# A change to a kernel

A Trainium2 kernel in raw Bass. Each change is traced through the code before it is run; then its result is given, and at the end why.

## The inputs

From the reference program:

~~~python
kernel_name = 'mk_adj_preln_d1_adj_r2_a1c786'
_drawn_inputs = setup_inputs
def setup_inputs(seed: int=0):
    np.random.seed(seed)
    _w = jnp.asarray
    def _rec_inputs():
        import jax
        import jax.numpy as jnp
        _gk = jax.random.key(seed)
        x = -0.0005207 + 1.001 * jax.random.normal(jax.random.fold_in(_gk, 1), (8, 1024, 64), jnp.float32)
        _a = jax.random.bernoulli(jax.random.fold_in(_gk, 2), 0.0078125, (8, 1024, 1024))
        adj = _a.astype(jnp.int32)
        return (x, adj)
    x, adj = _rec_inputs()
    def _L0_gnn_setup():
        import jax, jax.numpy as jnp
        import numpy as np
        B, M, D, H, NBT = (128, 128, 64, 8, 5)
        NEG_SLOPE = 0.2
        key = jax.random.key(seed)
        ks = jax.random.split(key, 10)
        s = 1.0 / np.sqrt(D)
        sp = 1.0 / np.sqrt(D * H)
        return {'atom_embeddings': jax.random.normal(ks[0], (B, M, D), dtype=jnp.float32), 'edges': jax.random.randint(ks[1], (B, M, M), 0, NBT, dtype=jnp.int32), 'Wq': jax.random.normal(ks[2], (D, D * H), dtype=jnp.float32) * s, 'bq': jnp.zeros((D * H,), dtype=jnp.float32), 'Wk': jax.random.normal(ks[3], (D, D * H), dtype=jnp.float32) * s, 'bk': jnp.zeros((D * H,), dtype=jnp.float32), 'Wv': jax.random.normal(ks[4], (D, D * H), dtype=jnp.float32) * s, 'bv': jnp.zeros((D * H,), dtype=jnp.float32), 'edge_bias': jax.random.normal(ks[5], (NBT, H), dtype=jnp.float32) * 0.1, 'Wp': jax.random.normal(ks[6], (D * H, D), dtype=jnp.float32) * sp, 'bp': jnp.zeros((D,), dtype=jnp.float32)}
    _L0_gnn_all = _L0_gnn_setup()
    _L0_gnn_in = {k: v for k, v in _L0_gnn_all.items() if k in ('Wq', 'bq', 'Wk', 'bk', 'Wv', 'bv', 'edge_bias', 'Wp', 'bp')}
    del _L0_gnn_all
    return {'x': x, 'adj': adj, 'L0_gnn_Wq': _L0_gnn_in['Wq'], 'L0_gnn_bq': _L0_gnn_in['bq'], 'L0_gnn_Wk': _L0_gnn_in['Wk'], 'L0_gnn_bk': _L0_gnn_in['bk'], 'L0_gnn_Wv': _L0_gnn_in['Wv'], 'L0_gnn_bv': _L0_gnn_in['bv'], 'L0_gnn_edge_bias': _L0_gnn_in['edge_bias'], 'L0_gnn_Wp': _L0_gnn_in['Wp'], 'L0_gnn_bp': _L0_gnn_in['bp']}
def setup_inputs(seed=0):
    import zlib
    import numpy as np
    out = dict(_drawn_inputs(seed))
    spreads = {'L0_gnn_bq': (0.0, 0.8),
     'L0_gnn_bk': (0.0, 0.8),
     'L0_gnn_bv': (0.0, 0.1),
     'L0_gnn_bp': (0.0, 0.1)}
    factors = {'L0_gnn_edge_bias': 6.929}
    for name, (base, spread) in spreads.items():
        noise = np.random.default_rng([zlib.crc32(name.encode()), seed]).standard_normal(out[name].shape)
        drawn = base * np.exp(spread * noise) if base else spread * noise
        out[name] = jnp.asarray(drawn.astype(out[name].dtype))
    for name, factor in factors.items():
        out[name] = (out[name] * factor).astype(out[name].dtype)
    return out
~~~

## The kernel

This version passes the check below. Parts that the changes do not touch are left out, as marked.

~~~python
from contextlib import ExitStack
import concourse.bass as bass
from concourse import mybir
ALU = mybir.AluOpType
ACT = mybir.ActivationFunctionType
AX_X = mybir.AxisListType.X
F32 = mybir.dt.float32
F32R = mybir.dt.float32r
BF16 = mybir.dt.bfloat16
I32 = mybir.dt.int32
P = 128
NEG = -(2.0 ** 100)
LEAST = -3.0e38
LEAST_KEPT = -(2.0 ** 90)
EPS = 1e-5
def preln_graph_attention(nc, x, adj, Wq, bq, Wk, bk, Wv, bv, edge_bias, Wp, bp, out):
    B, M, D = x.shape
    H = edge_bias.shape[1]
    assert (D, H, M, B % 2) == (64, 8, 1024, 0)
    TILES = B * M // P
    TPG = M // P
    MT = TPG // 2
    BLK = MT * P
    PAIRS = H // 2
    QSCALE = 1.0 / 8.0
    GQ = 16
    GPT = P // GQ
    CAP = 32
    SLOTS = TPG * CAP
# ... lines 30 to 38 stand in the diff
    out_blocks = out.rearrange("b (k t p) d -> (b k) p t d", p=P, t=MT)
    adj_tiles = adj.rearrange("b (t p) n -> (b t) p n", p=P)
    with ExitStack() as ctx, ExitStack() as prep, ExitStack() as fast:
        def sb(name, shape, dt=F32, stack=ctx):
            return stack.enter_context(nc.sbuf_tensor(name, shape, dt))
        def sem(name):
            return ctx.enter_context(nc.semaphore(name))
        ident = sb("ident", [P, P])
        q_bias = sb("q_bias", [P, H])
        u_rep = sb("u_rep", [P, 2, H, GQ], F32R)
        head_const = sb("head_const", [P, H])
        out_const = sb("out_const", [P, D])
        kind_bias = sb("kind_bias", [P, 5, H])
        flag_col = sb("flag_col", [P, 1])
        flag_top = sb("flag_top", [1, 1])
        other_kinds = sb("other_kinds", [1, 1], I32)
        x_all = sb("x_all", [P, TILES, D], F32, prep)
        x_sq = sb("x_sq", [P, TILES, D], F32, prep)
        nl_rest = sb("nl_rest", [P, TILES - TPG, P], F32R, prep)
        stage = sb("stage", [P, 2 * B - 2, 4 * P], F32R, prep)
        temp = sb("temp", [P, 3712], F32, prep)
        prep.close()
        q_hi = sb("q_hi", [P, 2, 2 * GPT, P], F32R, fast)
        q_lo = sb("q_lo", [P, 2, 2 * GPT, P], F32R, fast)
        t_sb = sb("t_sb", [P, 2, GPT, TPG, CAP], F32R, fast)
        w = sb("w", [P, 2 * RING, SLOTS], F32, fast)
        ot_sb = sb("ot_sb", [P, 2, H, P], F32, fast)
        mask_own = sb("mask_own", [P, 2, GPT, TPG, CAP], BF16, fast)
        mask_rows = sb("mask_rows", [P, 2, GPT, SLOTS], BF16, fast)
        pt = sb("pt", [P, 2, 2, 2, P], F32, fast)
        a_line = sb("a_line", [P, 2, SLOTS], F32, fast)
        o_all = sb("o_all", [P, H, D], F32, fast)
        beta_pick = sb("beta_pick", [P, 2, CAP, GQ], F32, fast)
        beta = sb("beta", [P, B * 2 * PPG], F32, fast)
        vecs = sb("vecs", [P, B * D], F32, fast)
        nat_sb = sb("nat_sb", [P, 2, GPT, 2, D + 1], F32, fast)
        h_nl = sb("h_nl", [P, TPG, P], F32R, fast)
        h_stack = sb("h_stack", [P, 2 * M], F32R, fast)
        adj_in = sb("adj_in", [P, 2, M], I32, fast)
        adj_bf = sb("adj_bf", [P, 2, M], BF16, fast)
        adj_t = sb("adj_t", [P, 2, TPG, P], F32R, fast)
        onehot = sb("onehot", [P, 2, TPG, GPT, CAP], F32R, fast)
        x_res = sb("x_res", [P, 2, MT, D], F32, fast)
        mean_rep = sb("mean_rep", [P, P], F32, fast)
        w_sum = sb("w_sum", [P, D], F32, fast)
        g_hi = sb("g_hi", [P, H, 2, D], F32R, fast)
        g_lo = sb("g_lo", [P, H, 2, D], F32R, fast)
        w_ext = sb("w_ext", [P, H, D + 1], F32, fast)
# ... lines 87 to 191 left out
        adj_ready = sem("adj_ready")
        a_turned = sem("a_turned")
# ... lines 194 to 209 left out
        q_hi_ready = sem("q_hi_ready")
        q_lo_ready = sem("q_lo_ready")
        beta_done = sem("beta_done")
        beta_picked = sem("beta_picked")
        beta_ready = sem("beta_ready")
        col_sums = sem("col_sums")
        mean_ready = sem("mean_ready")
        vec_done = sem("vec_done")
        vec_ready = sem("vec_ready")
        scores_ready = sem("scores_ready")
        scores_taken = sem("scores_taken")
        neg_ready = sem("neg_ready")
        shift_ready = sem("shift_ready")
        a_bias_ready = sem("a_bias_ready")
        a_ready = sem("a_ready")
        y_ready = sem("y_ready")
        y_turned = sem("y_turned")
        probs_ready = sem("probs_ready")
        nat_done = sem("nat_done")
        nat_copied = sem("nat_copied")
        pv_done = sem("pv_done")
        o_copied = sem("o_copied")
        proj_done = sem("proj_done")
        proj_taken = sem("proj_taken")
        den_ready = sem("den_ready")
        den_inv_ready = sem("den_inv_ready")
        alone_ready = sem("alone_ready")
        vec_added = sem("vec_added")
        sum_steps = sem("sum_steps")
        summed = sem("summed")
        x_added = sem("x_added")
        x_res_in = [sem(f"x_res_in{i}") for i in range(2)]
        out_done = [sem(f"out_done{i}") for i in range(2)]
        kinds_noted = sem("kinds_noted")
        vals_noted = sem("vals_noted")
        flag_steps = sem("flag_steps")
        flag_turned = sem("flag_turned")
        kinds_known = sem("kinds_known")
        def pair(b, s, lag):
            p = s - lag
            return p if p >= 0 and not (isinstance(b, int) and b == B - 1 and p >= PPG) else None
        def every(b, s, lag, period):
            p = pair(b, s, lag)
            return p // period if p is not None and p % period == 0 else None
        def tile(b, s, lag):
            return every(b, s, lag, 4)
        def piece(b, s, lag, count, stride=1):
            for f in range(count):
                t = tile(b, s, lag + stride * f)
# ... lines 259 to 264 stand in the diff
                if y is not None:
                    return y, i
            return None
        def beta_piece(b, s, lag):
            for half in range(2):
                g = every(b, s, lag + 4 * half, PPG)
                if g is not None:
                    return g, half
            return None
        def later(count, least=1):
            return not isinstance(count, int) or count >= least
        def slot(p, u):
            return (2 * p + u) % (2 * RING)
        block = ctx.enter_context(nc.Block())
        def dense_programs():
            UNITS = 2 * H * MT
            A, Y, TURN, SUM, EXP = 3, 4, 5, 5, 6
            PV, DEN_INV, O_COPY, ROWS, NORM, ADD = 15, 18, 22, 24, 25, 26
            CONST = 22
            QT = 5
            TWO_IN = 2
            BETA = 54
            K0 = 32
            ADDS = 1 + H
            parts_in = sem("d_parts_in")
            masks_ready = sem("d_masks_ready")
            stack_in = sem("d_stack_in")
            beta_products = sem("d_beta_products")
            beta_parts = sem("d_beta_parts")
            beta_ready = sem("d_beta_ready")
            v_products = sem("d_v_products")
            v_copied = sem("d_v_copied")
            q_products = sem("d_q_products")
            q_hi = sem("d_q_hi")
            q_lo = sem("d_q_lo")
            scores_ready = sem("d_scores_ready")
            scores_taken = sem("d_scores_taken")
            neg_ready = sem("d_neg_ready")
            shift_ready = sem("d_shift_ready")
            a_bias_ready = sem("d_a_bias_ready")
            a_ready = sem("d_a_ready")
            y_ready = sem("d_y_ready")
            y_turned = sem("d_y_turned")
            probs_ready = sem("d_probs_ready")
            den_sums = sem("d_den_sums")
            den_ready = sem("d_den_ready")
            pv_done = sem("d_pv_done")
            o_copied = sem("d_o_copied")
# ... lines 313 to 440 left out
            def dense_tensor(pe):
# ... lines 442 to 517 left out
                def step(b, k):
# ... lines 519 to 531 left out
                    if k >= PV and (k - PV) % 8 < TPG - 1 and runs(b, k - PV):
                        weigh_v(b, (k - PV) // 8, (k - PV) % 8)
# ... lines 534 to 540 left out
                    if runs(b, k - TURN):
                        turn_y(b, k - TURN)
# ... lines 543 to 554 left out
            def dense_scalar(act):
# ... lines 556 to 598 left out
                def step(b, k):
# ... lines 600 to 606 left out
                    if runs(b, k - SUM):
                        sum_exp(b, k - SUM)
# ... lines 609 to 618 left out
            def dense_vector(dve):
# ... lines 620 to 670 left out
                def step(b, k):
# ... lines 672 to 687 left out
                    if runs(b, k - Y):
                        i = (k - Y) % 8
                        dve.wait_ge(a_ready, UNITS * b + k - Y + 1)
# ... lines 691 to 716 left out
                    p = every(k, NORM, 8)
                    if p is not None and runs(b, k - NORM):
# ... lines 719 to 740 left out
        def _(sp):
            for i, (first, end) in enumerate(PARTS):
                sp.dma_start(x_all[:, first:end, :], x_tiles[:, first:end, :]).then_inc(x_in[i], 16)
            def load_adj(b, t):
                if later(TPG * b + t, 2):
                    sp.wait_ge(adj_ready, TPG * b + t - 1)
# ... lines 747 to 774 left out
            def step(b, s):
                t = tile(b, s, LOAD)
                if t is not None and later(TPG * b + t, 2):
                    load_adj(b, t)
                g = every(b, s, LOAD, PPG)
# ... lines 780 to 786 left out
                last = piece(b, s, TFILL + 1, 4)
# ... lines 788 to 792 left out
                t = tile(b, s, OUT)
# ... lines 794 to 804 left out
                load_x(0, half)
            for i, (first, end) in enumerate(PARTS[1:], 1):
                sp.wait_ge(nl_lo, i + 1)
                sp.dma_start(nl_store[first:end].rearrange("t p d -> p t d"),
                             nl_rest[:, first - TPG:end - TPG].bitcast(F32)).then_inc(nl_stored[i], 16)
            for j in range(2 * B):
                sp.wait_ge(stack_copied, j + 1)
                src = h_stack[:, BLK * j:BLK * j + BLK] if j < 2 else stage[:, j - 2]
                sp.dma_start(stack_store[:, BLK * j:BLK * j + BLK], src.bitcast(F32)).then_inc(stack_stored, 16)
            for i in range(3):
                sp.wait_ge(nl_stored[i], 16)
            sp.wait_ge(stack_stored, 16 * 2 * B)
            for s in range(K0):
                step(0, s)
            with sp.Fori(0, B // 2 - 1) as i:
                for odd in range(2):
                    for s in range(K0, K0 + PPG):
                        step(2 * i + odd, s)
            for s in range(K0, K0 + PPG):
                step(B - 2, s)
            for s in range(K0, K0 + PPG):
                step(B - 1, s)
            sp.wait_ge(kinds_known, 1)
            with sp.If(sp.value_load(other_kinds[0:1, 0:1]) > 0):
                dense_sync(sp)
        @block.gpsimd
        def _(pool):
            nc.gpsimd.memset(ident[:, :], 0.0).then_inc(ident_zero, 1)
            pool.wait_ge(ident_zero, 1)
            nc.gpsimd.affine_select(out=ident[:, :], in_=ident[:, :], compare_op=ALU.not_equal, fill=1.0, base=0,
                                    pattern=[[-1, P]], channel_multiplier=1).then_inc(ident_ready, 1)
            nc.gpsimd.memset(ones, 1.0).then_inc(ones_ready, 1)
            nc.gpsimd.memset(lower[:, :], 1.0).then_inc(ones_ready, 1)
            nc.gpsimd.iota(counts_int[:, :], pattern=[[1, CAP]], base=1, channel_multiplier=0).then_inc(ones_ready, 1)
            pool.wait_ge(ones_ready, 3)
            nc.gpsimd.tensor_scalar(counts_to[:, :], counts_int[:, :], 1.0, 0.0, ALU.mult, ALU.add).then_inc(consts_ready, 1)
            nc.gpsimd.affine_select(out=lower[:, :], in_=lower[:, :], compare_op=ALU.is_ge, fill=0.0, base=0,
                                    pattern=[[1, P]], channel_multiplier=-1).then_inc(consts_ready, 1)
            nc.gpsimd.memset(zeros[:, :], 0.0).then_inc(consts_ready, 1)
            nc.gpsimd.memset(val_top[:, :], 0.0).then_inc(consts_ready, 1)
            nc.gpsimd.memset(mask_bias[:, :], NEG).then_inc(consts_ready, 1)
            nc.gpsimd.memset(w_ext[:, :, :], 0.0).then_inc(consts_ready, 1)
            nc.gpsimd.memset(nat_sb[:, :, :, :, D:D + 1], 1.0).then_inc(consts_ready, 1)
            pool.wait_ge(consts_ready, 7)
            nc.gpsimd.memset(w_ext[D:D + 1, :, D:D + 1], 1.0).then_inc(consts_ready, 1)
            pool.wait_ge(consts_ready, 8)
            def convert(b, t):
                n = TPG * b + t
# ... lines 853 to 858 stand in the diff
            def add_heads(b, t):
                n, row = TPG * b + t, x_res[:, t // MT % 2, t % MT, :]
                pool.wait_ge(proj_taken, 2 * n + 2)
                pool.wait_ge(vec_added, n + 1)
                for i, heads in enumerate((4, 2, 1)):
                    if i:
                        pool.wait_ge(sum_steps, 3 * n + i)
                    nc.gpsimd.tensor_tensor(o_all[:, 0:heads, :], o_all[:, 0:heads, :], o_all[:, heads:2 * heads, :], ALU.add)\
                        .then_inc(sum_steps, 1)
                pool.wait_ge(sum_steps, 3 * n + 3)
                nc.gpsimd.tensor_tensor(row, row, o_all[:, 0, :], ALU.add).then_inc(summed, 1)
            def line(b, p, u):
                n = 2 * PPG * b + 2 * p + u
                i = slot(p, u)
                if later(n, 2):
                    pool.wait_ge(y_ready, n - 1)
                pool.wait_ge(a_bias_ready, PPG // 2 * b + p // 2 + 1)
                pool.nop(nofuse=True)
                nc.gpsimd.tensor_scalar(a_line[:, i % 2, :], w[:, i, :], 5.0, a_bias[:, i:i + 1], ALU.mult, ALU.add)\
                    .then_inc(a_ready, 1)
            def step(b, s):
                p = pair(b, s, A_LINE)
                if p is not None:
                    for u in range(2):
                        line(b, p, u)
                t = tile(b, s, CONV)
                if t is not None:
                    convert(b, t)
                t = tile(b, s, SUM)
                if t is not None:
                    add_heads(b, t)
                t = tile(b, s, X_ADD)
                if t is not None and t % MT == 0:
                    half, g = t // MT % 2, b + t // TPG
                    pool.wait_ge(x_res_in[half], 16 * g + 16)
                    nc.gpsimd.tensor_tensor(x_res[:, half], x_res[:, half],
                                            out_const[:, :].unsqueeze(1).to_broadcast([P, MT, D]), ALU.add)\
                        .then_inc(x_added, 1)
            for s in range(K0):
                step(0, s)
            with pool.Fori(0, B // 2 - 1) as i:
                for odd in range(2):
                    for s in range(K0, K0 + PPG):
                        step(2 * i + odd, s)
            for s in range(K0, K0 + PPG):
                step(B - 2, s)
            for s in range(K0, K0 + PPG):
                step(B - 1, s)
            pool.wait_ge(kinds_known, 1)
            with pool.If(pool.value_load(other_kinds[0:1, 0:1]) > 0):
                dense_gpsimd(pool)
        @block.tensor
        def _(pe):
            pe.wait_ge(weights_in, 16 * 10)
            pe.wait_ge(ident_ready, 1)
            for src, dst, c0 in ((wq_in, turn_banks[0], 0), (wk_in, turn_banks[0], 256), (wv_in, turn_banks[1], 0)):
                for c in range(PAIRS):
                    last = pe.transpose(dst[:, c0 + D * c:c0 + D * c + D], src[:, P * c:P * c + P], ident[0:D, 0:D])
            last.then_inc(w_turned, 1)
            pe.wait_ge(wT_ready, 3)
            pe.wait_ge(ones_ready, 1)
            pe.wait_ge(bias_products, PAIRS)
            both = slice(0, D), slice(D, P)
            for a, rows in enumerate(both):
                first, second = score_banks[a][:, 0:512], score_banks[a][:, 512:1024]
                for c in range(PAIRS):
                    pe.matmul(first[0:D, D * c:D * c + D], wqT[rows, c, :], wkT[rows, c, :], start=True, stop=True)
                    pe.matmul(first[0:D, 256 + c:257 + c], wqT[rows, c, :], bk_col[rows, c:c + 1], start=True, stop=True)
                    pe.matmul(second[0:D, D * c:D * c + D], wvT[rows, c, :], wp_in[rows, c, :], start=True, stop=True)
                    for dst in both:
                        pe.matmul(second[dst, 256 + c:257 + c], wkT[rows, c, :], bq_col[rows, c:c + 1],
                                  start=True, stop=True)
                sums = (o_bank, misc)[a][:, 0:PAIRS]
                pe.matmul(sums, ones[rows, :], bqk[rows, :], start=True, stop=False)
                last = pe.matmul(sums, ones[0:1, :], eb_row[:, a, :], start=False, stop=True)
            last.then_inc(fold_ready, 1)
            for c in range(PAIRS):
                pe.matmul(turn_banks[0][:, 0:D], ones, wp_bv[:, c, :], start=(c == 0), stop=False)
            pe.matmul(turn_banks[0][:, 0:D], ones[0:1, :], bp_row, start=False, stop=True).then_inc(fold_ready, 1)
            pe.wait_ge(folded, 6)
            for j in range(2 * B):
                pe.wait_ge(nl_lo, 1 if j < 2 else 2 if j < B else 3)
                if j >= 4:
                    pe.wait_ge(stack_copied, j - 3)
                for i in range(MT):
                    t = MT * j + i
                    src = h_nl[:, t, :] if t < TPG else nl_rest[:, t - TPG, :]
                    last = pe.transpose(halves4[j % 4][:, P * i:P * i + P], src.bitcast(F32), ident[:, :])
                last.then_inc(nl_turned, 1)
            pe.wait_ge(stack_copied, 2 * B)
            pe.wait_ge(consts_done, 1)
            pe.wait_ge(w_sum_ready, 1)
            def adj_bank_uses(b, s):
                t = tile(b, s, TURN_A)
                if t is not None:
                    yield adj_copied, TPG * b + t + 1
# ... lines 955 to 961 stand in the diff
                t = tile(b, s, RANK)
                if t is not None:
                    yield val_ready, TPG * b + t + 1
                due = beta_piece(b, s, BETA)
                if due is not None:
                    yield beta_picked, 2 * (b + due[0]) + due[1] + 1
                due = q_piece(b, s, QFILL)
                if due is not None:
                    yield q_lo_ready, 8 * (4 * b + due[0]) + 2 * due[1] + 2
                g = every(b, s, COLSUM, PPG)
                if g is not None:
                    yield mean_ready, b + g + 1
                g = every(b, s, VEC, PPG)
                if g is not None:
                    yield vec_ready, b + g + 1
            def free(uses, b, s, i):
                past = list(uses(b, s))[:i]
                while not past and s > 0:
                    s -= 1
                    past = list(uses(b, s))
                if past:
                    pe.wait_ge(*past[-1])
            def scores(b, p):
                n, t, y, i = PPG * b + p, p // 4, p // 8, p % 4
                if p % 8 == 0:
                    pe.wait_ge(q_lo_ready, 8 * (4 * b + y) + 8)
                if p % 4 == 0:
                    pe.wait_ge(t_copied, 4 * (TPG * b + t) + 4)
                if later(n):
                    pe.wait_ge(scores_taken, 2 * n)
                for u in range(2):
                    g = 2 * i + u
                    keys = t_sb[:, t % 2, g].rearrange("p t j -> p (t j)")
                    dst = row_bank[:, SLOTS * u:SLOTS * u + SLOTS]
                    pe.matmul(dst, q_hi[:, y % 2, GPT * (t % 2) + g, :], keys, start=True, stop=False)
                    last = pe.matmul(dst, q_lo[:, y % 2, GPT * (t % 2) + g, :], keys, start=False, stop=True)
                last.then_inc(scores_ready, 1)
            def turn_y(b, p):
                n = PPG * b + p
                pe.wait_ge(y_ready, 2 * n + 2)
                if later(n):
                    pe.wait_ge(probs_ready, n)
                for u in range(2):
                    for k in range(2):
                        last = pe.transpose(turned_bank[:, P * (2 * u + k):P * (2 * u + k) + P],
                                            w[:, slot(p, u), P * k:P * k + P], ident[:, :])
                last.then_inc(y_turned, 1)
            def gather_keys(b, t, f):
                n = TPG * b + t
                pe.wait_ge(onehot_ready, 4 * n + f + 1)
                if t % TPG == 0 and later(b + t // TPG):
                    pe.wait_ge(nl_in[f], 16 * (b + t // TPG))
                if later(n) or f:
                    pe.wait_ge(t_copied, 4 * n + f)
                for i in range(2):
                    last = pe.matmul(t_bank[:, 256 * i:256 * i + 256], h_nl[:, 2 * f + i, :],
                                     onehot[:, t % 2, 2 * f + i].rearrange("p g j -> p (g j)"), start=True, stop=True)
                last.then_inc(t_filled, 1)
            def gather_masks(b, t, f):
                n = TPG * b + t
                pe.wait_ge(onehot_ready, 4 * n + f + 1)
                if f == 0:
                    pe.wait_ge(adj_copied, n + 1)
                if later(n) or f:
                    pe.wait_ge(mask_copied, 4 * n + f)
                for i in range(2):
                    last = pe.matmul(m_bank[:, 256 * i:256 * i + 256], adj_t[:, t % 2, 2 * f + i, :],
                                     onehot[:, t % 2, 2 * f + i].rearrange("p g j -> p (g j)"), start=True, stop=True)
                last.then_inc(mask_filled, 1)
            def natural(b, p):
                n, t = PPG * b + p, p // 4
                if later(n):
                    pe.wait_ge(nat_copied, n)
                for u in range(2):
                    keys = t_sb[:, t % 2, p % 4 * 2 + u].rearrange("p t j -> p (t j)")
                    for k in range(2):
                        last = pe.matmul(nat_bank[:, D * (2 * u + k):D * (2 * u + k) + D], keys[:, P * k:P * k + P],
                                         both_halves[:, :], start=True, stop=True)
                last.then_inc(nat_done, 1)
            def weigh(b, p):
                n, t = PPG * b + p, p // 4
                pe.wait_ge(probs_ready, n + 1)
                pe.wait_ge(nat_copied, n + 1)
                if later(n):
                    pe.wait_ge(o_copied, n)
                for u in range(2):
                    for k in range(2):
                        last = pe.matmul(o_part[0:D + 1, P * u:P * u + P], nat_sb[:, t % 2, p % 4 * 2 + u, k, :],
                                         pt[:, p % 2, u, k, :], start=(k == 0), stop=(k == 1))
                last.then_inc(pv_done, 1)
            def turn_adj(b, t, s):
                pe.wait_ge(adj_ready, TPG * b + t + 1)
                free(adj_bank_uses, b, s, 0)
                for k in range(TPG):
                    last = pe.transpose(adj_bank[:, :].bitcast(BF16)[:, P * k:P * k + P], adj_bf[:, t % 2, P * k:P * k + P],
                                        ident_bf[:, :])
                last.then_inc(a_turned, 1)
            def count(b, t, s):
                free(adj_bank_uses, b, s, 0)
                for k in range(TPG):
                    last = pe.matmul(adj_bank[:, GPT * k:GPT * k + GPT], adj_bf[:, t % 2, P * k:P * k + P], groups[:, :],
                                     start=True, stop=True)
                last.then_inc(cnt_done, 1)
            def rank(b, t, s):
                pe.wait_ge(used_ready, TPG * b + t + 1)
                free(q_bank_uses, b, s, 0)
                pe.matmul(q_bank[:, 0:TPG * GPT], lower[:, :], used[:, t % 2, :], start=True, stop=True)\
                    .then_inc(rank_done, 1)
            def project(b, t, e, s):
                n = TPG * b + t
                pe.wait_ge(o_copied, 4 * n + 4)
                free(adj_bank_uses, b, s, len(list(adj_bank_uses(b, s))) - 1)
                for h in range(4):
                    last = pe.matmul(adj_bank[:, (D + 1) * h:(D + 1) * h + D + 1], ot_sb[0:D + 1, t % 2, 4 * e + h, :],
                                     w_ext[0:D + 1, 4 * e + h, :], start=True, stop=True)
                last.then_inc(proj_done, 1)
            def step(b, s):
                p = pair(b, s, SCORE)
                if p is not None:
                    scores(b, p)
                p = pair(b, s, TURN)
                if p is not None:
                    turn_y(b, p)
# ... lines 1085 to 1090 stand in the diff
                due = piece(b, s, MASK, 4)
                if due is not None:
                    gather_masks(b, *due)
# ... lines 1094 to 1108 stand in the diff
                    rank(b, t, s)
                    i += 1
                due = beta_piece(b, s, BETA)
                if due is not None:
                    g, half = due
                    if later(b + g):
                        pe.wait_ge(stack_in, 16 * (b + g))
                    free(q_bank_uses, b, s, i)
                    keys = h_stack[:, bass.ds(M * ((b + g) % 2) + BLK * half, BLK)]
                    for k in range(2):
                        last = pe.matmul(misc[:, :], u_rep[:, k].rearrange("p h q -> p (h q)"), keys,
                                         start=(k == 0), stop=(k == 1))
                    last.then_inc(beta_done, 1)
                    i += 1
                due = q_piece(b, s, QFILL)
                if due is not None:
                    y, c = due
                    g = b + y // 4
                    if y % 4 == 0 and c == 0 and later(g):
                        pe.wait_ge(stack_in, 16 * g)
                    free(q_bank_uses, b, s, i)
                    keys = h_stack[:, bass.ds(M * (g % 2) + 256 * (y % 4), 256)]
                    for a in range(2):
                        for k, part in enumerate((g_hi, g_lo)):
                            last = pe.matmul(misc[:, 256 * a:256 * a + 256],
                                             part[:, 2 * c + a].rearrange("p z d -> p (z d)"), keys,
                                             start=(k == 0), stop=(k == 1))
                    last.then_inc(q_filled, 1)
                    i += 1
                g = every(b, s, COLSUM, PPG)
                if g is not None:
                    free(q_bank_uses, b, s, i)
                    for k in range(TPG):
                        last = pe.matmul(misc[:, 0:2], h_nl[:, k, :], ones_r[:, :], start=(k == 0), stop=(k == TPG - 1))
                    last.then_inc(col_sums, 1)
                    i += 1
                g = every(b, s, VEC, PPG)
                if g is not None:
                    free(q_bank_uses, b, s, i)
                    pe.wait_ge(mean_ready, b + g + 1)
                    pe.matmul(misc[:, 0:D], mean_rep[:, :], w_sum[:, :], start=True, stop=True).then_inc(vec_done, 1)
                if isinstance(b, int) and b == B - 1 and s == K0 + 16:
                    free(q_bank_uses, b, s, i)
                    pe.wait_ge(flag_steps, 9)
                    pe.transpose(misc[0:1, 0:P], flag_col[:, :], ident[:, :]).then_inc(flag_turned, 1)
            for s in range(K0):
                step(0, s)
            with pe.Fori(0, B // 2 - 1) as i:
# ... lines 1157 to 1167 left out
        def _(act):
# ... lines 1169 to 1230 left out
            def copy_adj(b, t):
                n = TPG * b + t
                act.wait_ge(a_turned, n + 1)
# ... lines 1234 to 1285 left out
            def step(b, s):
                p = pair(b, s, TURN)
                if p is not None:
                    exp(b, p)
                p = pair(b, s, PV)
                if p is not None:
                    copy_o(b, p)
                due = piece(b, s, TFILL, 4)
                if due is not None:
                    copy_keys(b, *due)
                due = piece(b, s, MASK, 4)
                if due is not None:
                    copy_masks(b, *due)
                p = pair(b, s, SCORE)
                if p is not None:
                    copy_natural(b, p)
                t = tile(b, s, TURN_A)
# ... lines 1303 to 1330 left out
        def _(dve):
            def center(i):
                t, count = slice(*PARTS[i]), PARTS[i][1] - PARTS[i][0]
# ... lines 1334 to 1336 left out
                nc.vector.scalar_tensor_tensor(x_all[:, t, :], row_sum[:, t].unsqueeze(2).to_broadcast([P, count, D]),
# ... lines 1338 to 1345 left out
            def normed(i):
                t, count = slice(*PARTS[i]), PARTS[i][1] - PARTS[i][0]
# ... lines 1348 to 1350 left out
                nc.vector.scalar_tensor_tensor(x_all[:, t, :], x_all[:, t, :], 0.0,
                                               row_rstd[:, t].unsqueeze(2).to_broadcast([P, count, D]),
# ... lines 1353 to 1422 left out
            def flag_used(b, t):
                n = TPG * b + t
                dve.wait_ge(cnt_ready, n + 1)
                if later(n, 2):
                    dve.wait_ge(rank_done, n - 1)
                nc.vector.tensor_scalar(used[:, t % 2, :], cnt[:, t % 2, :], 1.0, None, ALU.min).then_inc(used_ready, 1)
# ... lines 1429 to 1437 left out
                for a in range(2):
                    head, n = 2 * c + a, 4 * b + y
                    dve.wait_ge(q_hi_ready, 8 * n + 2 * c + 2)
                    nc.vector.scalar_tensor_tensor(q_lo[:, y % 2, :, GQ * head:GQ * head + GQ],
                                                   misc[:, 256 * a:256 * a + 256].rearrange("p (g q) -> p g q", q=GQ),
                                                   q_bias[:, head:head + 1],
                                                   q_hi[:, y % 2, :, GQ * head:GQ * head + GQ].bitcast(F32),
                                                   ALU.add, ALU.subtract).then_inc(q_lo_ready, 1)
            def pick_beta(b, g, half):
                n = b + g
                dve.wait_ge(beta_done, 2 * n + half + 1)
                nc.vector.scalar_tensor_tensor(beta_pick[:, half], misc[:, :].rearrange("p (g q) -> p g q", q=GQ),
                                               head_rows[:, :], same_q[:, :].unsqueeze(1).to_broadcast([P, CAP, GQ]),
                                               ALU.add, ALU.mult).then_inc(beta_picked, 1)
                dve.wait_ge(beta_picked, 2 * n + half + 1)
                nc.vector.tensor_reduce(beta[:, bass.ds(2 * PPG * b + 2 * PPG * g + CAP * half, CAP)],
                                        beta_pick[:, half], AX_X, ALU.add).then_inc(beta_ready, 1)
            def take_scores(b, p, u):
                n, t, i = PPG * b + p, p // 4, slot(p, u)
                if u == 0:
                    if p % 4 == 0:
                        dve.wait_ge(mask_in[t % 2], 16 * H * (MT * b + t // 2 + 1))
                    if later(n, RING):
                        dve.wait_ge(y_turned, n - RING + 1)
                    dve.wait_ge(scores_ready, n + 1)
                dve.nop(nofuse=True)
                nc.vector.tensor_tensor_reduce(w[:, i, :], row_bank[:, SLOTS * u:SLOTS * u + SLOTS],
                                               mask_rows[:, t % 2, p % 4 * 2 + u, :], 0.25, LEAST_KEPT,
                                               ALU.add, ALU.max, wmax[:, i:i + 1]).then_inc(scores_taken, 1)
            def mark(b, t, f):
                n, cols = TPG * b + t, 2 * GPT
                if f == 0:
                    dve.wait_ge(val_ready, n + 1)
                if later(n, 2):
                    dve.wait_ge(mask_filled, 4 * n - 8 + f + 1)
                    dve.wait_ge(t_filled, 4 * n - 8 + f + 1)
                nc.vector.tensor_tensor(onehot[:, t % 2, 2 * f:2 * f + 2].rearrange("p t g j -> p (t g) j"),
                                        val[:, t % 2, cols * f:cols * f + cols].unsqueeze(2).to_broadcast([P, cols, CAP]),
                                        counts_to[:, :].unsqueeze(1).to_broadcast([P, cols, CAP]), ALU.is_equal)\
                    .then_inc(onehot_ready, 1)
            def step(b, s):
                p = pair(b, s, Y)
                if p is not None:
                    for u in range(2):
                        i = slot(p, u)
                        dve.wait_ge(a_ready, 2 * PPG * b + 2 * p + u + 1)
                        nc.vector.scalar_tensor_tensor(w[:, i, :], w[:, i, :], shift[:, i:i + 1], a_line[:, i % 2, :],
                                                       ALU.add, ALU.max).then_inc(y_ready, 1)
# ... lines 1486 to 1503 stand in the diff
                if t is not None:
                    take_ranks(b, t)
                four = p is not None and p % 2 == 1
                if four:
                    n = PPG // 2 * b + p // 2
                    cols = slice(slot(p - 1, 0), slot(p - 1, 0) + 4)
                    beta_four = beta[:, bass.ds(2 * PPG * b + 2 * p - 2, 4)]
                    if p % PPG == 1:
                        dve.wait_ge(beta_ready, 2 * (b + p // PPG) + 2)
                    dve.wait_ge(scores_taken, 2 * (PPG * b + p) + 2)
                    nc.vector.scalar_tensor_tensor(shift_neg[:, cols], wmax[:, cols], -5.0, beta_four,
                                                   ALU.mult, ALU.subtract).then_inc(neg_ready, 1)
                due = piece(b, s, ONEHOT, 4)
                if due is not None:
                    mark(b, *due)
                if four:
                    dve.wait_ge(neg_ready, n + 1)
                    nc.vector.scalar_tensor_tensor(shift[:, cols], wmax[:, cols], -1.0, shift_neg[:, cols],
                                                   ALU.mult, ALU.min).then_inc(shift_ready, 1)
                if t is not None and t % TPG == TPG - 1:
                    dve.wait_ge(val_ready, TPG * b + t + 1)
                    nc.vector.tensor_tensor(val_top[:, :], val_top[:, :], val_max[:, :], ALU.max).then_inc(vals_noted, 1)
                due = beta_piece(b, s, BETA + 1)
                if due is not None:
                    pick_beta(b, *due)
                due = q_piece(b, s, QFILL + 1)
                if due is not None:
                    low_q(b, *due)
                if four:
                    dve.wait_ge(shift_ready, n + 1)
                    nc.vector.tensor_tensor(a_bias[:, cols], shift[:, cols], beta_four, ALU.add).then_inc(a_bias_ready, 1)
                if isinstance(b, int) and b == B - 1:
                    flags(s)
            def norm(b, t, e):
                n, heads = TPG * b + t, slice(4 * e, 4 * e + 4)
                dve.wait_ge(proj_done, 2 * n + e + 1)
                if e == 0 and later(n):
                    dve.wait_ge(summed, n)
                parts = adj_bank[:, 0:4 * (D + 1)].rearrange("p (h d) -> p h d", d=D + 1)
                nc.vector.tensor_scalar(den[:, heads], parts[:, :, D], 1e-30, None, ALU.max).then_inc(den_ready, 1)
                if e == 0:
                    nc.vector.tensor_scalar(alone[:, :], parts[:, 0, D:D + 1], 0.5, None, ALU.is_lt).then_inc(alone_ready, 1)
                dve.wait_ge(den_ready, 2 * n + e + 1)
                nc.vector.reciprocal(den_inv[:, heads], den[:, heads]).then_inc(den_inv_ready, 1)
                if e == 0:
                    dve.wait_ge(alone_ready, n + 1)
                    if t % TPG == 0:
                        dve.wait_ge(vec_ready, b + t // TPG + 1)
# ... lines 1552 to 1608 left out
~~~

## The check

Each version is built for the chip and then run in the instruction-level simulator with its race detector on. The run must end, and the outputs must be finite and agree with the reference within bounds. A version can fail by a data race, a semaphore race, a deadlock, NaN or inf, wrong values, a read of memory that it has not written, or a refusal by the build. The simulator fills memory that was never written with NaN and refuses most reads of bytes that still belong to an earlier tile. The race detector takes semaphore waits and drains, with what follows from them, as order. Queue order serves between TensorE's matmuls and transposes, except in the row-tile case below; on another engine it does not order a compute instruction's write after an earlier compute instruction's read, whatever the distance. It also counts as data races, when nothing orders them, two engines on one PSUM bank and 32-partition quadrant, reads included; two matmuls from different row tiles of one tiling mode into one bank and quadrant; and two Pool instructions in which different Q7 cores both read or both write the same 16 partitions, the cores being counted from each operand's start partition. A wait on an engine's compute instruction covers its earlier compute instructions. Most reads of SBUF or PSUM bytes last written under another tensor's name are refused, padding included.

## Change 1, to the kernel above

~~~diff
--- before.py
+++ after.py
@@ -30,9 +30,9 @@
     PPG = 4 * TPG
     RING = 8
     PARTS = ((0, 8), (8, 32), (32, 64))
-    LOAD, CONV, TURN_A, COUNT, USED, RANK, VAL, ONEHOT = 0, 4, 5, 6, 7, 8, 9, 9
+    LOAD, CONV, COUNT, USED, RANK, TURN_A, VAL, ONEHOT = 0, 4, 7, 8, 8, 9, 9, 9
     MASK, MASK_OUT, TFILL, QFILL, BETA, COLSUM, VEC = 10, 14, 13, 9, 6, 18, 22
-    SCORE, A_LINE, Y, TURN, PV, X_ADD, PROJ, NORM, SUM, OUT = 17, 19, 20, 21, 22, 24, 27, 28, 30, 31
+    SCORE, A_LINE, Y, TURN, PV, X_ADD, PROJ, NORM, SUM, OUT = 17, 19, 20, 21, 22, 24, 28, 29, 32, 33
     K0 = 32
     x_tiles = x.rearrange("b (t p) d -> p (b t) d", p=P)
     x_blocks = x.rearrange("b (k t p) d -> (b k) p t d", p=P, t=MT)
@@ -259,6 +259,8 @@
                 if t is not None:
                     return t, f
             return None
+        def proj_piece(b, s):
+            return piece(b, s, PROJ, 2, 2)
         def q_piece(b, s, lag):
             for i in range(4):
                 y = every(b, s, lag + 2 * i, 8)
@@ -853,6 +855,7 @@
                 pool.wait_ge(adj_landed[t % 2], 16 * (MT * b + t // 2 + 1))
                 if later(n, 2):
                     pool.wait_ge(cnt_done, n - 1)
+                    pool.wait_ge(a_turned, n - 1)
                 pool.nop(nofuse=True)
                 nc.gpsimd.tensor_scalar(adj_bf[:, t % 2, :], adj_in[:, t % 2, :], 1.0, 0.0, ALU.mult, ALU.add)\
                     .then_inc(adj_ready, 1)
@@ -955,7 +958,7 @@
                 t = tile(b, s, COUNT)
                 if t is not None:
                     yield cnt_ready, TPG * b + t + 1
-                due = piece(b, s, PROJ, 2)
+                due = proj_piece(b, s)
                 if due is not None:
                     yield proj_taken, 2 * (TPG * b + due[0]) + due[1] + 1
             def q_bank_uses(b, s):
@@ -1085,6 +1088,15 @@
                 p = pair(b, s, PV)
                 if p is not None:
                     weigh(b, p)
+                due = proj_piece(b, s)
+                if due is not None:
+                    project(b, *due, s)
+                t = tile(b, s, TURN_A)
+                if t is not None:
+                    turn_adj(b, t, s)
+                t = tile(b, s, COUNT)
+                if t is not None:
+                    count(b, t, s)
                 due = piece(b, s, TFILL, 4)
                 if due is not None:
                     gather_keys(b, *due)
@@ -1094,15 +1106,6 @@
                 p = pair(b, s, SCORE)
                 if p is not None:
                     natural(b, p)
-                t = tile(b, s, TURN_A)
-                if t is not None:
-                    turn_adj(b, t, s)
-                t = tile(b, s, COUNT)
-                if t is not None:
-                    count(b, t, s)
-                due = piece(b, s, PROJ, 2)
-                if due is not None:
-                    project(b, *due, s)
                 i = 0
                 t = tile(b, s, RANK)
                 if t is not None:
@@ -1486,18 +1489,20 @@
                 t = tile(b, s, COUNT + 1)
                 if t is not None:
                     take_counts(b, t)
+                t = tile(b, s, USED)
+                if t is not None:
+                    flag_used(b, t)
                 p = pair(b, s, SCORE)
                 if p is not None:
                     for u in range(2):
                         take_scores(b, p, u)
-                t = tile(b, s, USED)
+                t = tile(b, s, VAL + 1)
                 if t is not None:
-                    flag_used(b, t)
                     if t % TPG == TPG - 1:
                         dve.wait_ge(adj_copied, TPG * b + t + 1)
                         cols = square_sums_adj[:, bass.ds(TPG * b + t - TPG + 1, TPG)]
                         nc.vector.tensor_tensor(cols, cols, cnt_sums[:, :], ALU.subtract).then_inc(kinds_noted, 1)
-                due = piece(b, s, NORM, 2)
+                due = piece(b, s, NORM, 2, 2)
                 if due is not None:
                     norm(b, *due)
                 t = tile(b, s, VAL)
~~~

### Trace

1. Hunks in order.
- Constants: COUNT 6→7, USED 7→8, TURN_A 5→9... the old line reads `TURN_A, COUNT, USED, RANK = 5, 6, 7, 8`. PROJ 27→28, NORM 28→29, SUM 30→32, OUT 31→33.
- `proj_piece`: project halves are now two steps apart.
- `convert`: adds a wait on `a_turned`, n-1.
- `adj_bank_uses`: uses `proj_piece`.
- PE step: project, turn_adj and count are issued after weigh and before gather_keys, and their old block is removed.
- DVE step: `flag_used` moves before `take_scores`; the `kinds_noted` subtraction moves to VAL+1 = 10; norm gets stride 2.

2. Which steps touch `adj_bank`? COUNT 7 gives s%4 = 3. TURN_A 9 gives s%4 = 1. PROJ 28 and 30 give s%4 = 0 and 2. So each step has at most one use. `project` passes `len(list(...)) - 1`, which is 0, so `free` looks back rather than at a turn_adj issued later in its own step. A self-wait would need two uses in one step, and there are none.

3. Bank hand-over in steady state.
- count at s%4 = 3 waits for `proj_taken` of half 1 (project at s-1, norm at lag 31, DVE step s).
- project half 0 at s%4 = 0 waits for `cnt_ready` (`take_counts` at lag 8, DVE step s).
- turn_adj at s%4 = 1 waits for `proj_taken` of half 0 (norm at lag 29, DVE step s).
- project half 1 at s%4 = 2 waits for `adj_copied` (ACT step s-1).

Can a DVE-step-s producer wait on something PE issues later in step s? Before norm, DVE waits on, among others, `a_ready` (Pool step s-1), `cnt_done` (PE s-1), `scores_ready` (scores, first in PE step s), `y_turned` n-7, `proj_done` (PE s-1), and `summed`. All are earlier.

4. First trips. At s=7, count t=0 finds no past use. At s=9, turn_adj walks back to s=7 and waits `cnt_ready` >= 1. At s=11, count t=1 finds s=9, `adj_copied` >= 1. At s=28, project (0,0) finds s=27, count t=5, `cnt_ready` >= 6. At s=30, it finds s=29, turn t=5, `adj_copied` >= 6.

5. Middle and last trips. In the loop at s=32, project for t=1 looks at s=31: count with p=24, t=6, value 8b+7, which is the same tile as p=56 of batch b-1. In batch B-1, `pair` stops p at 31, so count ends at s=35 and turn at s=37. Later projects find an earlier project: at s=56 (t=7, half 0) the past is s=54, `proj_taken` 2(8b+6)+2. Counts match.

6. Do the longer lags fit in 64 steps? Last tile p=28: project 56 and 58, norm 57 and 59, SUM 60, OUT 61. For lag 33, s=32 gives p=-1, which is None; the lost pair p=31 is not a multiple of 4, so no tile is dropped. SUM at lag 32 covers p 0 to 31 exactly.

7. `adj_bf[t%2]`. Count reads it at 4t+7 and turn_adj at 4t+9; convert for t+2 runs at 4t+12. `cnt_done` alone no longer covers the transpose, which now follows it on PE. The added `pool.wait_ge(a_turned, n - 1)` equals tile n-2's increment and closes the write-after-read. A later-issued instruction would be needed for a cycle, and 9 < 12.

8. `adj_t` and masks. gather_masks f=0 runs at lag 10 and waits `adj_copied` n+1, produced at lag 9. The tile's last gather is at 4t+13; tile t+2 turns at 4t+17, and `copy_adj` waits `a_turned`, which covers the earlier PE reads.

9. `used` and rank. flag_used at lag 8 follows take_counts in the same DVE step and waits `cnt_ready`. PE's rank in step 8 waits `used_ready`; count is one step back. Nothing on that path needs the same tile's rank.

10. `kinds_noted`. Tile 7's subtraction now falls at step 38; it waits `adj_copied` from ACT step 37. Is `cnt_sums` overwritten too soon? The next batch's take_counts is at step 40 and waits for cnt_done of step 39. That count waited for `proj_taken` from norm in DVE step 39, after the subtraction. Under the stated rule for waits this orders the write, even without a direct `kinds_noted` wait. The `cnt_sums` read follows the `cnt_ready` wait in flag_used. `flags(s)` is left out; the flag transpose comes only at s=48.

11. `o_all` and Pool. add_heads at 4t+32 waits `proj_taken` 2n+2, produced at 4t+31. Norm of tile t+1 half 0 is at 4t+33 and waits `summed` n, produced by Pool at 4t+32. No cycle. `x_res` half 0: last OUT is at 45, next X_ADD at 56, so a reload fits between; those SP lines are left out.

12. `ot_sb[t%2]`. project half 1 of tile t reads it in PE step 4t+30. copy_o for pair 4(t+2) writes the same slot in ACT step 4t+30. weigh of that pair is issued before project, so `pv_done` alone does not cover this read; with the old lags (27, 28) it would have. copy_o's waits are left out. If it waits on `proj_done`, is there a cycle? project's waits are `o_copied` 4n+4 (ACT step 4t+25) and `adj_copied` (step 4t+29), both before that copy, and project now stands directly behind weigh. So such a wait is satisfiable. The printed lines show no missing wait.

13. The moved PE block needs no new operand or tensor. `natural`, gather_keys and gather_masks keep their waits. The Trainium skill's PSUM page says TensorE, ScalarE and VectorE must not touch one bank and quadrant together; the chain of step 3 serialises `adj_bank` between all three.

14. Weighing: no printed line yields a cycle, a wrong count or an unordered access. The riskiest access is the `ot_sb` slot reuse in step 12, resting on unseen copy_o waits. Among the printed ones it is the `adj_bf` rewrite, closed by `pool.wait_ge(a_turned, n - 1)`. The forecast is a pass.

Verdict before the run: it passes the check (chance of passing: 77 in 100).

### Result

The version failed with a data race.

~~~text
RaceCondition: Single-core race (core 0)
READ(adj_bf) without proper synchronization with prior op WRITE(adj_bf) which is Pool instruction #19, but this READ is only synchronized with Pool instructions through #18.
Prior Instruction I-1313 :  PL TensorScalarPtr out=[dt.bfloat16@adj_bf_set:[[2048, 128], [1, 1024]]] in=[dt.int32@adj_in_set:[[2048, 128], [1, 1024]], 1, 0] op0=AluOpType.mult reverse0=False op1=AluOpType.add reverse1=False apply_transpose=False is_tensor_scalar_addr=False is_scalar_tensor_tensor=False is_tensor_tensor_scan=False negate_second_output=False  update:S[adj_ready]++1
Current Instruction I-4559 :  PE Matmult out=[dt.float32@bank4_set:[[512, 128], [1, 8]]] in=[dt.bfloat16@groups_set:[[8, 128], [1, 8]], dt.bfloat16@adj_bf_set:[[2048, 128], [1, 128]]] start_tensor_calc=True stop_tensor_calc=True tile_size=(128, 128) tile_position=(0, 0) 
~~~

## Trying a fix

The message has a PE matmul with `groups` and `adj_bf` as inputs and eight output columns, the shape issued by `count`. PE is ordered only after Pool instruction 18, while Pool's instruction 19, the writer in `convert`, is what raises `adj_ready`. `count` has no wait on that semaphore. It relied on `turn_adj` of the same tile, issued at lag 5 before count's lag 6, to wait for `TPG * b + t + 1`. The new constants put `count` at 7 and `turn_adj` at 9, so the first reader of the converted tile is unguarded; `free` concerns only the bank. The trace checked the rewrite of `adj_bf`, not its first read. The repair must make `count` wait for its tile's conversion. A wait inside `count` keeps the new order. The later wait in `turn_adj` may stay.

~~~diff
--- before.py
+++ after.py
@@ -1061,4 +1061,5 @@
                 last.then_inc(a_turned, 1)
             def count(b, t, s):
+                pe.wait_ge(adj_ready, TPG * b + t + 1)
                 free(adj_bank_uses, b, s, 0)
                 for k in range(TPG):
~~~

Each `convert` raises `adj_ready` once, so tile n is covered by n + 1. Conversion is at lag 4 and needs only the previous-but-one tile's count and transpose, at relative lags -1 and 1, so the wait at lag 7 closes no cycle. The remaining risk is `ot_sb`: the second half of `project` now follows the `weigh` whose copy reuses the slot, and the waits of `copy_o` are left out. A pass is more likely than not. Chance of passing: 73 in 100.

The patched version passed the check.

The run confirms that the added wait removes the race and causes no deadlock; the patched version was not run on a chip. The patch cures the fault and keeps the new order, lags and spacing of the halves. `turn_adj` now repeats a wait that `count` has already made for the same tile, so that line could go. Two sentences of the try say too much. `convert` also waits on `adj_landed` for its load, so it does not need only the earlier count and transpose. And only the first tiles were unguarded: from tile 4 on, `turn_y` in count's own step waits on `y_ready`, which follows through `a_ready` from a Pool instruction issued after that tile's `convert`. The forecast's worry about `ot_sb` rested on left-out lines of `copy_o`, and the check reported no race there.

## Why change 1 failed

The architecture page of the Trainium skill gives the rule: engines run in parallel and order each other only through semaphores. Before the change, the wait in `turn_adj` came first on the PE queue and so protected the later reads in `count` as well. On a chip PE could count the first tiles from stale or half-written `adj_bf`, so the hazard is real.

The trace in hindsight. Step 7 went wrong. It treated `adj_bf[t%2]` only as a write after reads and closed it with `pool.wait_ge(a_turned, n - 1)`. The read after the write was never tested, though the step itself noted that count reads at 4t+7 and turn_adj at 4t+9. Step 4 even ran count for t=0 at s=7, found no past use of the bank, and did not notice that nothing was then waited for at all.

Step 13 spoke of the moved block's operands and did not ask which wait the later reader had supplied. Step 14 is false where it says that no printed line yields an unordered access. It named the `adj_bf` rewrite as the riskiest printed access: the right buffer, the wrong direction.

To carry over. When a change reorders two readers of one buffer on an engine, check that the reader now issued first is still ordered after the producer, by its own wait or by one issued before it, directly or through other engines, since a wait left in the later reader does not cover it.
